# A change to a kernel

A Trainium2 kernel in Tile for eight cores. Each change is traced through the code before it is run; then its result is given, and at the end why.

## The inputs

From the reference program:

~~~python
kernel_name = 'mk_prb_d1_jaxref_r4_321df6'
_drawn_inputs = setup_float32
def setup_float32(seed: int=0):
    np.random.seed(seed)
    _w = jnp.asarray
    def _L0_attn_setup():
        import jax, jax.numpy as jnp
        import numpy as np
        NUM_HEADS = 16
        ROPE_BASE = 10000.0
        def _rotate_half(x):
            half = x.shape[-1] // 2
            x1, x2 = (x[..., :half], x[..., half:])
            return jnp.concatenate((-x2, x1), axis=-1)
        def _rope_cos_sin(seq_len, dim, dtype):
            inv_freq = 1.0 / ROPE_BASE ** (jnp.arange(0, dim, 2, dtype=jnp.float32) / dim)
            t = jnp.arange(seq_len, dtype=jnp.float32)
            freqs = jnp.einsum('i,j->ij', t, inv_freq)
            emb = jnp.concatenate((freqs, freqs), axis=-1)
            return (emb.astype(dtype), None)
        key = jax.random.key(0)
        k1, k2, k3 = jax.random.split(key, 3)
        B, S, D = (4, 256, 512)
        return {'hidden_states': jax.random.normal(k1, (B, S, D), dtype=jnp.float32), 'w_qkv': jax.random.normal(k2, (3 * D, D), dtype=jnp.float32) * 0.02, 'b_qkv': jax.random.normal(k3, (3 * D,), dtype=jnp.float32) * 0.02}
    _L0_attn_in = _L0_attn_setup()
    def _L0_ffn_setup():
        import jax, jax.numpy as jnp
        import numpy as np
        GROUP_SIZE = 64
        def ternary_quant(w_fp32, g=GROUP_SIZE):
            w = w_fp32.astype(jnp.bfloat16)
            w_g = w.reshape(-1, g)
            scale = jnp.clip(jnp.mean(jnp.abs(w_g), axis=-1, keepdims=True), 1e-08, None)
            q = jnp.clip(jnp.round(w_g / scale), -1, 1)
            w_hat = (q * scale).reshape(w.shape)
            return w + jax.lax.stop_gradient(w_hat - w)
        def rms_norm(x):
            eps = jnp.finfo(x.dtype).eps.astype(jnp.float32)
            xf = x.astype(jnp.float32)
            inv = jax.lax.rsqrt(jnp.mean(xf * xf, axis=-1, keepdims=True) + eps)
            return (xf * inv).astype(x.dtype)
        key = jax.random.key(0)
        k1, k2, k3 = jax.random.split(key, 3)
        B, S, D = (2, 512, 512)
        H = 4 * D
        x = jax.random.normal(k1, (B, S, D), dtype=jnp.float32).astype(jnp.bfloat16)
        w_gate_up = jax.random.normal(k2, (2 * H, D), dtype=jnp.float32) * 0.02
        w_proj = jax.random.normal(k3, (D, H), dtype=jnp.float32) * 0.02
        return {'x': x, 'w_gate_up': w_gate_up, 'w_proj': w_proj}
    _L0_ffn_in = _L0_ffn_setup()
    _d = {'L0_attn_hidden_states': _L0_attn_in['hidden_states'], 'L0_attn_w_qkv': _L0_attn_in['w_qkv'], 'L0_attn_b_qkv': _L0_attn_in['b_qkv'], 'L0_ffn_w_gate_up': _L0_ffn_in['w_gate_up'], 'L0_ffn_w_proj': _L0_ffn_in['w_proj']}
    _x0 = _d['L0_attn_hidden_states']
    _d['L0_attn_hidden_states'] = jax.random.normal(jax.random.fold_in(jax.random.key(0), 1), (1, 4096, 512), dtype=_x0.dtype)
    del _x0
    return _d
def setup_float32(seed=0):
    import zlib
    import numpy as np
    out = dict(_drawn_inputs(seed))
    spreads = {}
    factors = {'L0_attn_w_qkv': 2.983, 'L0_attn_b_qkv': 3.284}
    for name, (base, spread) in spreads.items():
        noise = np.random.default_rng([zlib.crc32(name.encode()), seed]).standard_normal(out[name].shape)
        drawn = base * np.exp(spread * noise) if base else spread * noise
        out[name] = jnp.asarray(drawn.astype(out[name].dtype))
    for name, factor in factors.items():
        out[name] = (out[name] * factor).astype(out[name].dtype)
    return out
def setup_inputs():
    return {k: jnp.asarray(v).astype(jnp.bfloat16) for k, v in setup_float32(0).items()}
~~~

## The kernel

This version passes the check below. Parts that the changes do not touch are left out, as marked.

~~~python
import math
import numpy as np
import concourse.bass as bass
from concourse import mybir
F32 = mybir.dt.float32
BF = mybir.dt.bfloat16
I32 = mybir.dt.int32
ALU = mybir.AluOpType
ACT = mybir.ActivationFunctionType
AX = mybir.AxisListType
ENG = mybir.EngineType
GROUPS = [list(range(8))]
EIGHT = ("core_a", "core_b", "hbm")
S, D, HD = 4096, 512, 32
SCALE = 1.0 / math.sqrt(HD)
TOP = 86.0
PAIR_LIMIT = (TOP / SCALE) ** 2 * 0.97
VS = 2.0 ** -20
L_LOW, L_HIGH, L_FLOOR = VS * math.exp(-50.0), VS * math.exp(TOP - 0.5), 1e-32
MAGIC = 12582912.0
LN_EPS = 1e-5
RMS_EPS = float(np.finfo(np.float32).eps)
# ... lines 23 to 29 left out
def rope_tables():
# ... lines 31 to 35 left out
    return np.tile(c, (4, 1)).astype(np.float32), np.tile(s, (4, 1)).astype(np.float32)
def kernel(tc, ins, outs):
# ... lines 38 to 47 left out
    bones_d = nc.inline_tensor(np.kron(np.eye(4), np.ones((32, 1))).astype(ml_dtypes.bfloat16), name="bones")
    PSUM = bass.MemoryType.PSUM
    with (
        tc.tile_pool(name="const", bufs=1) as cp,
        tc.tile_pool(name="work", bufs=2) as wk,
        tc.tile_pool(name="pp", bufs=6) as ppool,
        tc.tile_pool(name="psS", bufs=3, space=PSUM) as psS,
        tc.tile_pool(name="psV", bufs=1, space=PSUM) as psV,
        tc.tile_pool(name="psF", bufs=1, space=PSUM) as psF,
        tc.tile_pool(name="scratch", bufs=1, space=bass.MemoryType.DRAM) as dp,
    ):
        xT = [cp.tile([128, 8, 4, 128], BF, name=f"xT{i}") for i in range(4)]
        orecv = [xT[s // 2][:, 4 * (s % 2):4 * (s % 2) + 4].rearrange("p r k t -> p (r k t)").rearrange("p (r f) -> p r f", r=8)
                 for s in range(8)]
        wgu = cp.tile([128, 4, 8, 4, 128], BF, name="wgu")
        wp = cp.tile([128, 8, 2, 512], BF, name="wp")
        frecv = [cp.tile([128, 8, 64], BF, name=f"frecv{i}") for i in range(4)]
        fsend = [cp.tile([128, 8, 64], BF, name=f"fsend{i}") for i in range(4)]
        QK = cp.tile([128, S], BF, name="QK")
        KQ = cp.tile([128, S], BF, name="KQ")
        V = cp.tile([128, 32, 2, 33], BF, name="V")
        hT = cp.tile([128, 16, 512], BF, name="hT")
        xn, gu_raw, gu_q, guT = (hT[:, 4 * a:4 * a + 4, :] for a in range(4))
        mine = cp.tile([128, 4, 4, 128], BF, name="mine")
        xt = cp.tile([128, 4, 512], BF, name="xt")
        attn = cp.tile([128, 8, 256], BF, name="attn")
        qk_d = dp.tile([128, S], BF, name="qk_d")
        wp_raw = cp.tile([128, 4, 256], BF, name="wp_raw")
        wp_q = cp.tile([128, 4, 256], BF, name="wp_q")
        wpT = cp.tile([128, 2, 512], BF, name="wpT")
        ident = cp.tile([128, 128], BF, name="ident")
        bones = cp.tile([128, 4], BF, name="bones")
        wq_raw = cp.tile([128, 512], BF, name="wq_raw")
        wv_raw = cp.tile([64, 512], BF, name="wv_raw")
        wA = cp.tile([128, 4, 128], BF, name="wA")
        wV = cp.tile([128, 4, 64], BF, name="wV")
        bqk = cp.tile([128, 1], BF, name="bqk")
        bcol = cp.tile([128, 1], F32, name="bcol")
        bv = cp.tile([1, 64], BF, name="bv")
        bvrow = cp.tile([1, 512], BF, name="bvrow")
        mhalf = cp.tile([128, 4], F32, name="mhalf")
        cmask = cp.tile([128, 2, 128], F32, name="cmask")
        onesrow = cp.tile([1, 128], BF, name="onesrow")
        ones32 = cp.tile([128, 128], F32, name="ones32")
        ssacc = cp.tile([128, 512], F32, name="ssacc")
        rr = cp.tile([128, 4], F32, name="rr")
        rstd = cp.tile([128, 4], F32, name="rstd")
        kp = cp.tile([1, 2], F32, name="kp")
        run = cp.tile([1, 1], F32, name="run")
        lall = cp.tile([128, 64], F32, name="lall")
        gfin = cp.tile([128, 1], F32, name="gfin")
        cnt = cp.tile([128, 1], I32, name="cnt")
        order = tc.manual_schedule()
# ... lines 101 to 112 left out
        def load_cs(i):
            cs[i] = wk.tile([128, 2, 1024], BF, name="cs")
# ... lines 115 to 126 left out
        warm = cp.tile([1, 1], F32, name="warm")
# ... lines 128 to 137 left out
        with coll as cc:
            def gather(sem, dst, src, dst_tile):
                inc = cc.remote_dma_broadcast_einops(dst, src, remote_sem=cc.sems[sem], repeat="R p f -> S p R f")
                cc.wait_inc(cc.sems[sem], inc, acquire=[dst_tile])
            tq = psS.tile([128, 4, 128], BF, name="tq", tag="S")
            for kd in range(4):
                nc.tensor.transpose(tq[:, kd, :], wq_raw[:, 128 * kd:128 * kd + 128], ident[:])
            tv = psS.tile([128, 4, 64], BF, name="tv", tag="S")
# ... lines 146 to 150 left out
            def ln_stats(i):
                st = wk.tile([128, 6], F32, name="st")
                mv = wk.tile([128, 2], F32, name="mv", bufs=4)
                nc.vector.bn_stats(st[:], xt[:, i, :])
                nc.vector.bn_aggr(mv[:], st[:])
                nc.vector.tensor_scalar(mv[:, 1:2], mv[:, 1:2], LN_EPS, None, op0=ALU.add)
                nc.gpsimd.tensor_tensor(rstd[:, i:i + 1], mv[:, 1:2], mhalf[:, 0:1], op=ALU.pow)
                mvs.append(mv)
            def ln_apply(i):
                nc.vector.tensor_scalar(xn[:, i, :], xt[:, i, :], mvs[i][:, 0:1], rstd[:, i:i + 1],
                                        op0=ALU.subtract, op1=ALU.mult)
                tp = psS.tile([128, 4, 128], BF, name="tp", tag="S")
                for kd in range(4):
                    nc.tensor.transpose(tp[:, kd, :], xn[:, i, 128 * kd:128 * kd + 128], ident[:])
                nc.scalar.copy(mine[:, i, :, :], tp[:])
            def send_x(i):
                gather(i, xT[i][:].rearrange("p r k t -> p r (k t)"), mine[:, i, :, :].rearrange("p k t -> p (k t)"), xT[i][:])
            quant = {}
            def quant_a(key, raw, qt, n):
                g = n // 64
                src = raw.rearrange("p (g e) -> p g e", e=64)
                sc = cp.tile([128, g], F32, name=f"sc{key}")
                scb = cp.tile([128, g], BF, name=f"scb{key}")
                inv = cp.tile([128, g], F32, name=f"inv{key}")
                nc.vector.tensor_reduce(sc[:], src, axis=AX.X, op=ALU.add, apply_absolute_value=True)
                nc.vector.tensor_scalar(scb[:], sc[:], 1.0 / 64, 1e-8, op0=ALU.mult, op1=ALU.max)
                nc.vector.reciprocal(inv[:], scb[:])
                q = qt.rearrange("p (g e) -> p g e", e=64)
                nc.gpsimd.tensor_tensor(q, src, inv[:].unsqueeze(2).to_broadcast([128, g, 64]), op=ALU.mult)
                quant[key] = (qt, q, scb, g)
            def quant_b(key):
                qt, q, scb, g = quant[key]
                nc.vector.tensor_scalar(qt, qt, MAGIC, MAGIC, op0=ALU.add, op1=ALU.subtract)
                nc.vector.tensor_scalar(qt, qt, 1.0, -1.0, op0=ALU.min, op1=ALU.max)
                nc.gpsimd.tensor_tensor(q, q, scb[:].unsqueeze(2).to_broadcast([128, g, 64]), op=ALU.mult)
            def gu_send(m):
                tw = psF.tile([128, 4, 128], BF, name="tw", tag="F")
                for kd in range(4):
                    nc.tensor.transpose(tw[:, kd, :], gu_q[:, m, 128 * kd:128 * kd + 128], ident[:])
                dst = guT[:, m, :].rearrange("p (k t) -> p k t", k=4)
                nc.scalar.copy(dst, tw[:])
                gather(4 + m, wgu[:, m].rearrange("p r k t -> p r (k t)"), guT[:, m, :], wgu[:, m])
            def wp_send():
                for hb in range(2):
                    tw = psF.tile([128, 4, 128], BF, name="tw", tag="F")
                    for m in range(4):
                        nc.tensor.transpose(tw[:, m, :], wp_q[:, m, 128 * hb:128 * hb + 128], ident[:])
                    nc.vector.tensor_copy(wpT[:, hb, :], tw[:].rearrange("p m t -> p (m t)"))
                gather(8, wp[:].rearrange("p r k t -> p r (k t)"), wpT[:].rearrange("p k t -> p (k t)"), wp[:])
            raws, qbs, sqs, mxs, shs, t1s, qks = {}, {}, {}, {}, {}, {}, {}
            def qk_mm(j, pool, tag, on_act=False):
                i, r0 = j // 2, 4 * (j % 2)
                if j % 2 == 0:
                    qbs[i] = wk.tile([128, 1024], BF, name="qb")
                    sqs[i] = wk.tile([128, 1024], BF, name="sq", bufs=1)
                    shs[i] = wk.tile([128, 1024], BF, name="sh", bufs=1)
                    t1s[i] = wk.tile([128, 1024], BF, name="t1", bufs=1)
                    raws[i] = wk.tile([128, 1024], BF, name="raw")
                c = slice(512 * (j % 2), 512 * (j % 2) + 512)
                ps = pool.tile([128, 512], F32, name="ps", tag=tag)
                for kd in range(4):
                    nc.tensor.matmul(ps[:], wA[:, kd, :], xT[i][:, r0:r0 + 4, kd, :], start=kd == 0, stop=kd == 3)
                if on_act:
                    nc.scalar.activation(qbs[i][:, c], ps[:], ACT.Identity, bias=bcol[:, 0:1])
                    nc.scalar.activation(sqs[i][:, c], ps[:], ACT.Square, bias=bcol[:, 0:1])
                else:
                    nc.vector.tensor_scalar(qbs[i][:, c], ps[:], bcol[:, 0:1], None, op0=ALU.add)
            def square(i, c0, c1):
                nc.gpsimd.tensor_tensor(sqs[i][:, c0:c1], qbs[i][:, c0:c1], qbs[i][:, c0:c1], op=ALU.mult)
            def rope_cos(i, c0, c1, eng):
                eng.tensor_tensor(t1s[i][:, c0:c1], qbs[i][:, c0:c1], cs[i][:, 0, c0:c1], op=ALU.mult)
            def rope_sh(i, c0, c1):
                nc.vector.stream_shuffle(shs[i][:, c0:c1], qbs[i][:, c0:c1], [(a + 16) % 32 for a in range(32)])
            def rope_sin(i, c0, c1):
                nc.vector.tensor_tensor(shs[i][:, c0:c1], shs[i][:, c0:c1], cs[i][:, 1, c0:c1], op=ALU.mult)
            def rope_add(i, c0, c1):
                nc.vector.tensor_tensor(raws[i][:, c0:c1], t1s[i][:, c0:c1], shs[i][:, c0:c1], op=ALU.add)
                if c1 == 1024:
# ... lines 229 to 238 left out
            def v_chunk(i, pool, tag, on_act=False):
                ps = pool.tile([128, 8, 64], F32, name="ps", tag=tag)
                nc.tensor.matmul(ps[:].rearrange("p r f -> p (r f)"), onesrow[:], bvrow[:], start=True, stop=False, skip_group_check=True)
                for r in range(8):
                    for kd in range(4):
                        nc.tensor.matmul(ps[:, r, :], xT[i][:, r, kd, :], wV[:, kd, :], start=False, stop=kd == 3, skip_group_check=True)
                dst, src = V[:, 8 * i:8 * i + 8, :, 0:32], ps[:].rearrange("p r (h d) -> p r h d", h=2)
                if on_act:
                    nc.scalar.copy(dst, src)
                else:
                    nc.vector.tensor_copy(dst, src)
            gates = {}
            def norm1(j):
                ps = psF.tile([4, 512], F32, name="ps", tag="F")
                nc.tensor.matmul(ps[:], bones[:], sqs[j // 2][:, 512 * (j % 2):512 * (j % 2) + 512], start=True, stop=True)
                if j % 2 == 0:
                    mxs[j // 2] = wk.tile([4, 2, 4], BF, name="mx")
                nc.vector.tensor_reduce(mxs[j // 2][:, j % 2, :], ps[:].rearrange("p (b t) -> p b t", b=4), axis=AX.X, op=ALU.max)
            def norm2_ops(i):
                ps = psF.tile([1, 4, 8], F32, name="ps", tag="F")
                q = wk.tile([1, 2, 8], F32, name="row")
                k1, k2, k3, k4 = (wk.tile([1, 2, 9], F32, name=f"kp{a}") for a in range(4))
                pr = wk.tile([1, 2, 8], F32, name="pr")
                rm = wk.tile([1, 1], F32, name="rm")
                gt = wk.tile([1, 1], BF, name="gt")
                gates[i] = gt
                def shift(dst, src, n):
                    def f():
                        nc.vector.tensor_copy(dst[:, :, 0:n], src[:, :, 0:n])
                        nc.vector.tensor_tensor(dst[:, :, n:9], src[:, :, n:9], src[:, :, 0:9 - n], op=ALU.max)
                    return f
                def start():
                    for g in range(4):
                        nc.tensor.matmul(ps[:, g, :], ident[0:4, g:g + 1], mxs[i][:].rearrange("p c b -> p (c b)"), start=True, stop=True)
                    nc.vector.tensor_copy(k1[:, :, 1:9], ps[:, 2:4, :])
                    nc.vector.tensor_copy(k1[:, :, 0], kp[:])
                    nc.vector.tensor_copy(q[:], ps[:, 0:2, :])
                def last():
                    nc.vector.tensor_copy(kp[:], k1[:, :, 8])
                    nc.vector.tensor_tensor(run[:], run[:], rm[:], op=ALU.max)
                    nc.vector.tensor_scalar(gt[:], run[:], PAIR_LIMIT, None, op0=ALU.is_le)
                def prod():
                    nc.vector.tensor_tensor(pr[:], q[:], k1[:, :, 0:8], op=ALU.mult)
                    nc.vector.tensor_reduce(rm[:], pr[:].rearrange("p h b -> p (h b)"), axis=AX.X, op=ALU.max)
                return [start, shift(k2, k1, 1), shift(k3, k2, 2), shift(k4, k3, 4), shift(k1, k4, 8), prod, last]
            def norm2(i):
                for f in norm2_ops(i):
                    f()
            gbs = {}
            def norm3(i):
                ps = psF.tile([128, 1], F32, name="ps", tag="F")
                nc.tensor.matmul(ps[:], onesrow[:], gates[i][:], start=True, stop=True)
                gb = wk.tile([128, 1], F32, name="gb")
                nc.vector.tensor_copy(gb[:], ps[:])
                gbs[i] = gb
            def gate_qk(i, c0, c1, eng):
                sl = slice(1024 * i + c0, 1024 * i + c1)
                nc.vector.tensor_scalar(QK[:, sl], raws[i][:, c0:c1], gbs[i][:], None, op0=ALU.mult)
                swap(sl, eng)
            gates_m1 = {}
            def ffn_gate(k):
                m, r = k // 4, k % 4
                ps = psF.tile([128, 512], F32, name="ps", tag="F")
                for kd in range(4):
                    nc.tensor.matmul(ps[:], wgu[:, m, r, kd, :], mine[:, :, kd, :], start=kd == 0, stop=kd == 3)
                gc = wk.tile([128, 512], F32, name="gc")
                nc.vector.tensor_copy(gc[:], ps[:])
                gates_m1[k] = gc
            def ffn_act(k):
                gc = gates_m1[k]
                th = wk.tile([128, 512], F32, name="th")
                nc.scalar.activation(th[:], gc[:], ACT.Tanh, scale=0.5)
                m1 = th
                nc.vector.scalar_tensor_tensor(m1[:], th[:], 1.0, gc[:], op0=ALU.add, op1=ALU.mult)
                gates_m1[k] = m1
            def ffn_up(k):
                m, r = k // 4, k % 4
                hi = 4 * r + m
                ps = psF.tile([128, 512], F32, name="ps", tag="F")
                for kd in range(4):
                    nc.tensor.matmul(ps[:], wgu[:, m, 4 + r, kd, :], mine[:, :, kd, :], start=kd == 0, stop=kd == 3)
                nc.vector.scalar_tensor_tensor(hT[:, hi, :], gates_m1[k][:], 0.5, ps[:], op0=ALU.mult, op1=ALU.mult)
                if k == 0:
                    nc.gpsimd.tensor_tensor(ssacc[:], hT[:, hi, :], hT[:, hi, :], op=ALU.mult)
                else:
                    hsq = wk.tile([128, 512], F32, name="hsq")
                    nc.gpsimd.tensor_tensor(hsq[:], hT[:, hi, :], hT[:, hi, :], op=ALU.mult)
                    nc.gpsimd.tensor_tensor(ssacc[:], ssacc[:], hsq[:], op=ALU.add)
            def ffn_ss():
                ps = psF.tile([128, 4], F32, name="ps", tag="F")
                for tt in range(4):
                    nc.tensor.matmul(ps[:, tt:tt + 1], ssacc[:, 128 * tt:128 * tt + 128], ones32[:, 0:1], start=True, stop=True)
                ssm = wk.tile([128, 4], F32, name="ssm")
                nc.vector.tensor_scalar(ssm[:], ps[:], 1.0 / 2048, RMS_EPS, op0=ALU.mult, op1=ALU.add)
                nc.gpsimd.tensor_tensor(rr[:], ssm[:], mhalf[:], op=ALU.pow)
            proj_ps = {}
            def ffn_proj(tt, part):
                if part == 0:
                    proj_ps[tt] = psF.tile([128, 512], F32, name="ps", tag="F")
                ps = proj_ps[tt]
                for m in range(4 * part, 4 * part + 4):
                    nc.tensor.matmul(ps[:], hT[:, m, 128 * tt:128 * tt + 128], wp[:, m // 2, m % 2, :], start=m == 0, stop=m == 15)
                if part == 3:
                    nc.vector.scalar_tensor_tensor(fsend[tt][:], ps[:].rearrange("p (s f) -> p s f", s=8), rr[:, tt:tt + 1],
                                                   xt[:, tt, :].rearrange("p (s f) -> p s f", s=8), op0=ALU.mult, op1=ALU.add)
                    inc = cc.remote_dma_broadcast_einops(frecv[tt][:], fsend[tt][:], remote_sem=cc.sems[9 + tt], rearrange="R p S f -> S p R f")
                    cc.wait_inc(cc.sems[9 + tt], inc, acquire=[frecv[tt][:]])
            units = []
            for s in range(8):
# ... lines 348 to 352 left out
            def segs(u):
                s, kind, kb = u
                if kind in ("full", "A"):
                    return [(kb, 0, 0)]
                if kind == "B":
                    return [(kb, 1, 0), (kb + 2, 3, 384)]
                return [(kb, 2, 0)]
            def scores(ns, after_first=None):
                tiles = {}
                for n in ns:
                    u = units[n]
                    s = u[0]
                    g = 64 * (n % 2)
                    kt, qt = (KQ, QK) if g == 0 else (QK, KQ)
                    ps = psS.tile([128, 2, 512], F32, name="sc", tag="S")
                    tiles[n] = ps
                    for h in range(2):
                        p0 = g + 32 * h
                        for kb, qb, col in segs(u):
                            w = 128 * (4 - qb)
                            nc.tensor.matmul(ps[:, h, col:col + w], kt[p0:p0 + 32, 128 * kb:128 * kb + 128],
                                             qt[p0:p0 + 32, 512 * s + 128 * qb:512 * s + 512],
                                             start=True, stop=True, tile_position=(p0, 0))
                for n in ns:
                    u = units[n]
                    ps = tiles[n]
                    if u[1] != "full":
                        for kb, qb, col in segs(u):
                            blk = ps[:, :, col:col + 128]
                            nc.vector.scalar_tensor_tensor(blk, blk, TOP / SCALE, cmask[:], op0=ALU.min, op1=ALU.add)
                    P = ppool.tile([128, 2, 512], BF, name="P")
                    w = 256 if u[1] == "C" else 512
                    nc.scalar.activation(P[:, :, 0:w], ps[:, :, 0:w], ACT.Exp, scale=SCALE)
                    probs[n] = P
                    if after_first is not None:
                        after_first()
                        after_first = None
            acc = {}
            def pv(n):
                u = units[n]
                s = u[0]
                P = probs.pop(n)
                first = s not in acc
                if first:
                    acc[s] = psV.tile([128, 4, 2, 33], F32, name="acc")
                a = acc[s]
                done = n == last[s]
                for kb, qb0, col in segs(u):
                    for h in range(2):
                        for qb in range(qb0, 4):
                            c = col + 128 * (qb - qb0)
                            nc.tensor.matmul(a[:, qb, h, :], P[:, h, c:c + 128], V[:, kb, h, :],
                                             start=first, stop=(done and h == 1 and qb == 3), skip_group_check=True)
                            first = False
                if s == 7 and u[1] == "C":
                    nc.vector.tensor_copy(lall[:, 56:64].rearrange("p (q h) -> p q h", q=4), a[:, :, :, 32])
                if done:
                    av = wk.tile([128, 4, 2, 33], F32, name="av")
                    nc.vector.tensor_copy(av[:], a[:])
                    l = av[:, :, :, 32]
                    if s < 7:
                        nc.vector.tensor_copy(lall[:, 8 * s:8 * s + 8].rearrange("p (q h) -> p q h", q=4), l)
                    rl = wk.tile([128, 4, 2, 1], F32, name="rl")
                    nc.vector.tensor_scalar(rl[:, :, :, 0], l, L_FLOOR, None, op0=ALU.max)
                    nc.vector.reciprocal(rl[:], rl[:])
                    if s == 7:
                        nc.vector.tensor_scalar(rl[:], rl[:], gfin[:], None, op0=ALU.mult)
                    nc.vector.tensor_tensor(attn[:, s, :].rearrange("p (q h d) -> p q h d", q=4, h=2), av[:, :, :, 0:32],
                                            rl[:].to_broadcast([128, 4, 2, 32]), op=ALU.mult)
            def flag():
                lm = wk.tile([128, 2], F32, name="lm")
                nc.vector.tensor_reduce(lm[:, 0:1], lall[:], axis=AX.X, op=ALU.min)
                nc.vector.tensor_reduce(lm[:, 1:2], lall[:], axis=AX.X, op=ALU.max)
                nc.vector.tensor_scalar(lm[:, 0:1], lm[:, 0:1], L_LOW, None, op0=ALU.is_lt)
                nc.vector.tensor_scalar(lm[:, 1:2], lm[:, 1:2], L_HIGH, None, op0=ALU.is_gt)
                nv = wk.tile([1, 1], F32, name="nv")
                nc.vector.tensor_scalar(nv[:], run[:], PAIR_LIMIT, None, op0=ALU.is_gt)
                ps = psF.tile([128, 1], F32, name="ps", tag="F")
                nc.tensor.matmul(ps[:], ones32[:], lm[:, 0:1], start=True, stop=False)
                nc.tensor.matmul(ps[:], ones32[:], lm[:, 1:2], start=False, stop=False)
                nc.tensor.matmul(ps[:], ones32[0:1, :], nv[:], start=False, stop=True)
                nc.vector.tensor_copy(cnt[:], ps[:])
                nc.vector.tensor_scalar(gfin[:], ps[:], 0.5, None, op0=ALU.is_lt)
            def safe_path():
                qa = hT[0:32].rearrange("p (h a) b -> p h (a b)", h=2)
                ka = wp[0:32].rearrange("p (h a) k b -> p h (a k b)", h=2)
                flat = wgu[:].rearrange("p m r k t -> p (m r k t)")
                sc = flat[:, 0:8192].bitcast(F32)
                P = flat[:, 8192:12288]
                PT = flat[:, 12288:16384].rearrange("p (k t) -> p k t", k=32)
                for h in range(2):
                    nc.sync.dma_start(out=qa[:, h, :], in_=qk_d[32 * h:32 * h + 32, :])
                    nc.sync.dma_start(out=ka[:, h, :], in_=qk_d[64 + 32 * h:96 + 32 * h, :])
                kidx = mine[:].rearrange("p i k t -> p (i k t)").bitcast(F32)
                mk = xt[:].rearrange("p i c -> p (i c)").bitcast(F32)
                qidx = wk.tile([128, 4], F32, name="qidx", bufs=1)
                nc.gpsimd.iota(kidx, pattern=[[1, 1024]], base=0, channel_multiplier=0, allow_small_or_imprecise_dtypes=True)
                nc.gpsimd.iota(qidx[:], pattern=[[-1024, 4]], base=0, channel_multiplier=1, allow_small_or_imprecise_dtypes=True)
                av_ = attn[:].rearrange("p s f -> p (s f)")
                with tc.For_i(0, 32, 1) as qb:
                    for h in range(2):
                        p0 = 32 * h
                        for c in range(4):
                            ps = psS.tile([128, 2, 512], F32, name="sc", tag="S")
                            for e in range(2):
                                k0 = 1024 * c + 512 * e
                                nc.tensor.matmul(ps[:, e, :], qa[:, h, bass.ds(qb * 128, 128)], ka[:, h, k0:k0 + 512], start=True, stop=True)
                            nc.vector.tensor_scalar(mk, kidx, qidx[:, c:c + 1], -1e30, op0=ALU.is_gt, op1=ALU.mult)
                            nc.vector.scalar_tensor_tensor(sc[:, 1024 * c:1024 * c + 1024], ps[:].rearrange("p e f -> p (e f)"), SCALE,
                                                           mk, op0=ALU.mult, op1=ALU.add)
                        mxr = wk.tile([128, 1], F32, name="mxr")
                        nc.vector.tensor_reduce(mxr[:], sc, axis=AX.X, op=ALU.max)
                        nc.vector.tensor_scalar(mxr[:], mxr[:], -1.0, None, op0=ALU.mult)
                        nc.scalar.activation(P, sc, ACT.Exp, bias=mxr[:])
                        for c in range(4):
                            tp = psS.tile([128, 8, 128], BF, name="tp", tag="S")
                            for e in range(8):
                                nc.tensor.transpose(tp[:, e, :], P[:, 1024 * c + 128 * e:1024 * c + 128 * e + 128], ident[:])
                            nc.vector.tensor_copy(PT[:, 8 * c:8 * c + 8, :], tp[:])
                        o = psF.tile([128, 33], F32, name="o", tag="F")
                        for k in range(32):
                            nc.tensor.matmul(o[:], PT[:, k, :], V[:, k, h, :], start=k == 0, stop=k == 31)
                        rl = wk.tile([128, 1], F32, name="rlf")
                        nc.vector.reciprocal(rl[:], o[:, 32:33])
                        nc.vector.tensor_scalar(av_[:, bass.ds(qb * 64 + p0, 32)], o[:, 0:32], rl[:], None, op0=ALU.mult)
                    nc.vector.tensor_scalar(qidx[:], qidx[:], 128.0, None, op0=ALU.add)
                nc.vector.tensor_tensor(frecv[3][:, 4:8, :], frecv[3][:, 4:8, :], attn[:, 7, :].rearrange("p (q f) -> p q f", q=4), op=ALU.add)
            def finish(s):
                i, r0 = s // 2, 4 * (s % 2)
                fin = wk.tile([128, 256], BF, name="fin", bufs=5)
                nc.vector.tensor_tensor(fin[:].rearrange("p (q f) -> p q f", q=4), attn[:, s, :].rearrange("p (q f) -> p q f", q=4),
                                        frecv[i][:, r0:r0 + 4, :], op=ALU.add)
                gather(12 + 1 + s, orecv[s], fin[:], orecv[s])
# ... lines 486 to 491 left out
            scratch = psS.tile([128, 512], F32, name="scratch", tag="S")
            def qa_(m):
                quant_a(f"g{m}", gu_raw[:, m, :], gu_q[:, m, :], 512)
# ... lines 495 to 504 left out
            nc.vector.tensor_scalar(bvrow[:].rearrange("p (r f) -> p r f", r=8), bv[:].unsqueeze(1).to_broadcast([1, 8, 64]), VS, None, op0=ALU.mult)
# ... lines 506 to 515 left out
            qk_mm(0, psS, "S", True)
            qk_mm(1, psS, "S", True)
# ... lines 518 to 520 left out
            v_chunk(0, psS, "S", True)
# ... lines 522 to 537 left out
            scores([0, 1])
            gate_qk(0, 512, 1024, nc.vector)
            qk_mm(2, psF, "F")
            scores([2])
            square(1, 0, 512)
            qk_mm(3, psF, "F")
# ... lines 544 to 552 left out
            def step1():
                v_chunk(1, psF, "F")
                quant_b("g1")
                rope_sin(1, 0, 1024)
                qa_(2)
# ... lines 558 to 574 left out
            def qk_pair(i, part):
                if part == 0:
                    qk_mm(2 * i, psF, "F")
                    square(i, 0, 512)
                else:
                    qk_mm(2 * i + 1, psF, "F")
                    square(i, 512, 1024)
                    rope_sh(i, 0, 1024)
                    rope_cos(i, 0, 1024, nc.vector)
# ... lines 584 to 591 left out
            for tok in (["f"] * 3 + ["q4", "q5", "v2"] + ["f"] * 7 + ["q6", "q7", "v3"] + ["f"] * 6 + ["ss"]
# ... lines 593 to 596 left out
                elif tok[0] == "v":
                    seq.append(("v", int(tok[1]), lambda i=int(tok[1]): v_chunk(i, psF, "F")))
# ... lines 599 to 631 left out
            for b, ns in enumerate(pairs, start=1):
                if pend_act is not None:
                    scores(ns, lambda k=pend_act: ffn_act(k))
                    pend_act = None
                else:
                    scores(ns)
                for f in aux.get(b, []):
                    f()
# ... lines 640 to 644 left out
                if b in main:
                    kind, j, f = main[b]
                    f()
                    if kind == "gate":
                        pend_act = j
# ... lines 650 to 656 left out
                if checked and sent < 7:
# ... lines 658 to 672 left out
~~~

## The check

Each version is built for the chip and then run in the instruction-level simulator with its race detector on. The run must end, and the outputs must be finite and agree with the reference within bounds. A version can fail by a data race, a semaphore race, a deadlock, NaN or inf, wrong values, a read of memory that it has not written, or a refusal by the build. The simulator fills memory that was never written with NaN and refuses most reads of bytes that still belong to an earlier tile. Tile gives a tile its slot at its first write; tiles of one tag take their slots in the order in which the code first writes them, while other ready work may be reordered; a deadlock over slots is found when the kernel is built.

## Change 1, to the kernel above

~~~diff
--- before.py
+++ after.py
@@ -84,7 +84,7 @@
         bqk = cp.tile([128, 1], BF, name="bqk")
         bcol = cp.tile([128, 1], F32, name="bcol")
         bv = cp.tile([1, 64], BF, name="bv")
-        bvrow = cp.tile([1, 512], BF, name="bvrow")
+        bvrow = cp.tile([1, 256], BF, name="bvrow")
         mhalf = cp.tile([128, 4], F32, name="mhalf")
         cmask = cp.tile([128, 2, 128], F32, name="cmask")
         onesrow = cp.tile([1, 128], BF, name="onesrow")
@@ -97,6 +97,23 @@
         lall = cp.tile([128, 64], F32, name="lall")
         gfin = cp.tile([128, 1], F32, name="gfin")
         cnt = cp.tile([128, 1], I32, name="cnt")
+        fbank = psF.tile([128, 2, 256], F32, name="fbank")
+        turn = [0]
+        class Half:
+            def __init__(self, shape, dt):
+                turn[0] ^= 1
+                v = fbank[:, turn[0], :]
+                if dt is BF:
+                    v = v.bitcast(BF)
+                n = 1
+                for a in shape[1:]:
+                    n *= a
+                v = v[0:shape[0], 0:n]
+                if len(shape) == 3:
+                    v = v.rearrange("p (a b) -> p a b", a=shape[1])
+                self.ap = v
+            def __getitem__(self, key):
+                return self.ap[key]
         order = tc.manual_schedule()
         order.__enter__()
         pid = nc.sync.partition_id()
@@ -184,7 +201,7 @@
                 nc.vector.tensor_scalar(qt, qt, 1.0, -1.0, op0=ALU.min, op1=ALU.max)
                 nc.gpsimd.tensor_tensor(q, q, scb[:].unsqueeze(2).to_broadcast([128, g, 64]), op=ALU.mult)
             def gu_send(m):
-                tw = psF.tile([128, 4, 128], BF, name="tw", tag="F")
+                tw = Half([128, 4, 128], BF)
                 for kd in range(4):
                     nc.tensor.transpose(tw[:, kd, :], gu_q[:, m, 128 * kd:128 * kd + 128], ident[:])
                 dst = guT[:, m, :].rearrange("p (k t) -> p k t", k=4)
@@ -192,13 +209,13 @@
                 gather(4 + m, wgu[:, m].rearrange("p r k t -> p r (k t)"), guT[:, m, :], wgu[:, m])
             def wp_send():
                 for hb in range(2):
-                    tw = psF.tile([128, 4, 128], BF, name="tw", tag="F")
+                    tw = Half([128, 4, 128], BF)
                     for m in range(4):
                         nc.tensor.transpose(tw[:, m, :], wp_q[:, m, 128 * hb:128 * hb + 128], ident[:])
                     nc.vector.tensor_copy(wpT[:, hb, :], tw[:].rearrange("p m t -> p (m t)"))
                 gather(8, wp[:].rearrange("p r k t -> p r (k t)"), wpT[:].rearrange("p k t -> p (k t)"), wp[:])
             raws, qbs, sqs, mxs, shs, t1s, qks = {}, {}, {}, {}, {}, {}, {}
-            def qk_mm(j, pool, tag, on_act=False):
+            def qk_mm(j, on_act=False):
                 i, r0 = j // 2, 4 * (j % 2)
                 if j % 2 == 0:
                     qbs[i] = wk.tile([128, 1024], BF, name="qb")
@@ -207,14 +224,21 @@
                     t1s[i] = wk.tile([128, 1024], BF, name="t1", bufs=1)
                     raws[i] = wk.tile([128, 1024], BF, name="raw")
                 c = slice(512 * (j % 2), 512 * (j % 2) + 512)
-                ps = pool.tile([128, 512], F32, name="ps", tag=tag)
-                for kd in range(4):
-                    nc.tensor.matmul(ps[:], wA[:, kd, :], xT[i][:, r0:r0 + 4, kd, :], start=kd == 0, stop=kd == 3)
                 if on_act:
+                    ps = psS.tile([128, 512], F32, name="ps", tag="S")
+                    for kd in range(4):
+                        nc.tensor.matmul(ps[:], wA[:, kd, :], xT[i][:, r0:r0 + 4, kd, :], start=kd == 0, stop=kd == 3)
                     nc.scalar.activation(qbs[i][:, c], ps[:], ACT.Identity, bias=bcol[:, 0:1])
                     nc.scalar.activation(sqs[i][:, c], ps[:], ACT.Square, bias=bcol[:, 0:1])
-                else:
-                    nc.vector.tensor_scalar(qbs[i][:, c], ps[:], bcol[:, 0:1], None, op0=ALU.add)
+                    return
+                for e in range(2):
+                    ps = Half([128, 256], F32)
+                    for kd in range(4):
+                        nc.tensor.matmul(ps[:], wA[:, kd, :], xT[i][:, r0 + 2 * e:r0 + 2 * e + 2, kd, :], start=kd == 0, stop=kd == 3)
+                    c0 = 512 * (j % 2) + 256 * e
+                    nc.vector.tensor_scalar(qbs[i][:, c0:c0 + 256], ps[:], bcol[:, 0:1], None, op0=ALU.add)
+                    if e == 0:
+                        yield
             def square(i, c0, c1):
                 nc.gpsimd.tensor_tensor(sqs[i][:, c0:c1], qbs[i][:, c0:c1], qbs[i][:, c0:c1], op=ALU.mult)
             def rope_cos(i, c0, c1, eng):
@@ -236,26 +260,35 @@
                 else:
                     eng.tensor_copy(KQ[0:64, sl], QK[64:128, sl])
                     eng.tensor_copy(KQ[64:128, sl], QK[0:64, sl])
-            def v_chunk(i, pool, tag, on_act=False):
-                ps = pool.tile([128, 8, 64], F32, name="ps", tag=tag)
-                nc.tensor.matmul(ps[:].rearrange("p r f -> p (r f)"), onesrow[:], bvrow[:], start=True, stop=False, skip_group_check=True)
-                for r in range(8):
-                    for kd in range(4):
-                        nc.tensor.matmul(ps[:, r, :], xT[i][:, r, kd, :], wV[:, kd, :], start=False, stop=kd == 3, skip_group_check=True)
-                dst, src = V[:, 8 * i:8 * i + 8, :, 0:32], ps[:].rearrange("p r (h d) -> p r h d", h=2)
-                if on_act:
-                    nc.scalar.copy(dst, src)
-                else:
-                    nc.vector.tensor_copy(dst, src)
+            def v_chunk(i, on_act=False):
+                for e in range(2):
+                    if on_act:
+                        ps = psS.tile([128, 4, 64], F32, name="ps", tag="S")
+                    else:
+                        ps = Half([128, 4, 64], F32)
+                    nc.tensor.matmul(ps[:].rearrange("p r f -> p (r f)"), onesrow[:], bvrow[:], start=True, stop=False, skip_group_check=True)
+                    for r in range(4):
+                        for kd in range(4):
+                            nc.tensor.matmul(ps[:, r, :], xT[i][:, 4 * e + r, kd, :], wV[:, kd, :], start=False, stop=kd == 3, skip_group_check=True)
+                    dst = V[:, 8 * i + 4 * e:8 * i + 4 * e + 4, :, 0:32]
+                    src = ps[:].rearrange("p r (h d) -> p r h d", h=2)
+                    if on_act:
+                        nc.scalar.copy(dst, src)
+                    else:
+                        nc.vector.tensor_copy(dst, src)
+                    if e == 0:
+                        yield
             gates = {}
             def norm1(j):
-                ps = psF.tile([4, 512], F32, name="ps", tag="F")
-                nc.tensor.matmul(ps[:], bones[:], sqs[j // 2][:, 512 * (j % 2):512 * (j % 2) + 512], start=True, stop=True)
                 if j % 2 == 0:
                     mxs[j // 2] = wk.tile([4, 2, 4], BF, name="mx")
-                nc.vector.tensor_reduce(mxs[j // 2][:, j % 2, :], ps[:].rearrange("p (b t) -> p b t", b=4), axis=AX.X, op=ALU.max)
+                for e in range(2):
+                    ps = Half([4, 256], F32)
+                    c0 = 512 * (j % 2) + 256 * e
+                    nc.tensor.matmul(ps[:], bones[:], sqs[j // 2][:, c0:c0 + 256], start=True, stop=True)
+                    nc.vector.tensor_reduce(mxs[j // 2][:, j % 2, 2 * e:2 * e + 2], ps[:].rearrange("p (b t) -> p b t", b=2), axis=AX.X, op=ALU.max)
             def norm2_ops(i):
-                ps = psF.tile([1, 4, 8], F32, name="ps", tag="F")
+                ps = Half([1, 4, 8], F32)
                 q = wk.tile([1, 2, 8], F32, name="row")
                 k1, k2, k3, k4 = (wk.tile([1, 2, 9], F32, name=f"kp{a}") for a in range(4))
                 pr = wk.tile([1, 2, 8], F32, name="pr")
@@ -286,7 +319,7 @@
                     f()
             gbs = {}
             def norm3(i):
-                ps = psF.tile([128, 1], F32, name="ps", tag="F")
+                ps = Half([128, 1], F32)
                 nc.tensor.matmul(ps[:], onesrow[:], gates[i][:], start=True, stop=True)
                 gb = wk.tile([128, 1], F32, name="gb")
                 nc.vector.tensor_copy(gb[:], ps[:])
@@ -298,11 +331,14 @@
             gates_m1 = {}
             def ffn_gate(k):
                 m, r = k // 4, k % 4
-                ps = psF.tile([128, 512], F32, name="ps", tag="F")
-                for kd in range(4):
-                    nc.tensor.matmul(ps[:], wgu[:, m, r, kd, :], mine[:, :, kd, :], start=kd == 0, stop=kd == 3)
                 gc = wk.tile([128, 512], F32, name="gc")
-                nc.vector.tensor_copy(gc[:], ps[:])
+                for e in range(2):
+                    ps = Half([128, 256], F32)
+                    for kd in range(4):
+                        nc.tensor.matmul(ps[:], wgu[:, m, r, kd, :], mine[:, 2 * e:2 * e + 2, kd, :], start=kd == 0, stop=kd == 3)
+                    nc.vector.tensor_copy(gc[:, 256 * e:256 * e + 256], ps[:])
+                    if e == 0:
+                        yield
                 gates_m1[k] = gc
             def ffn_act(k):
                 gc = gates_m1[k]
@@ -314,10 +350,14 @@
             def ffn_up(k):
                 m, r = k // 4, k % 4
                 hi = 4 * r + m
-                ps = psF.tile([128, 512], F32, name="ps", tag="F")
-                for kd in range(4):
-                    nc.tensor.matmul(ps[:], wgu[:, m, 4 + r, kd, :], mine[:, :, kd, :], start=kd == 0, stop=kd == 3)
-                nc.vector.scalar_tensor_tensor(hT[:, hi, :], gates_m1[k][:], 0.5, ps[:], op0=ALU.mult, op1=ALU.mult)
+                for e in range(2):
+                    ps = Half([128, 256], F32)
+                    for kd in range(4):
+                        nc.tensor.matmul(ps[:], wgu[:, m, 4 + r, kd, :], mine[:, 2 * e:2 * e + 2, kd, :], start=kd == 0, stop=kd == 3)
+                    c = slice(256 * e, 256 * e + 256)
+                    nc.vector.scalar_tensor_tensor(hT[:, hi, c], gates_m1[k][:, c], 0.5, ps[:], op0=ALU.mult, op1=ALU.mult)
+                    if e == 0:
+                        yield
                 if k == 0:
                     nc.gpsimd.tensor_tensor(ssacc[:], hT[:, hi, :], hT[:, hi, :], op=ALU.mult)
                 else:
@@ -325,22 +365,29 @@
                     nc.gpsimd.tensor_tensor(hsq[:], hT[:, hi, :], hT[:, hi, :], op=ALU.mult)
                     nc.gpsimd.tensor_tensor(ssacc[:], ssacc[:], hsq[:], op=ALU.add)
             def ffn_ss():
-                ps = psF.tile([128, 4], F32, name="ps", tag="F")
+                ps = Half([128, 4], F32)
                 for tt in range(4):
                     nc.tensor.matmul(ps[:, tt:tt + 1], ssacc[:, 128 * tt:128 * tt + 128], ones32[:, 0:1], start=True, stop=True)
                 ssm = wk.tile([128, 4], F32, name="ssm")
                 nc.vector.tensor_scalar(ssm[:], ps[:], 1.0 / 2048, RMS_EPS, op0=ALU.mult, op1=ALU.add)
                 nc.gpsimd.tensor_tensor(rr[:], ssm[:], mhalf[:], op=ALU.pow)
+                yield
             proj_ps = {}
             def ffn_proj(tt, part):
-                if part == 0:
-                    proj_ps[tt] = psF.tile([128, 512], F32, name="ps", tag="F")
-                ps = proj_ps[tt]
-                for m in range(4 * part, 4 * part + 4):
-                    nc.tensor.matmul(ps[:], hT[:, m, 128 * tt:128 * tt + 128], wp[:, m // 2, m % 2, :], start=m == 0, stop=m == 15)
+                for q in range(2):
+                    e, m0 = part // 2, 8 * (part % 2) + 4 * q
+                    if m0 == 0:
+                        proj_ps[tt] = Half([128, 256], F32)
+                    ps = proj_ps[tt]
+                    for m in range(m0, m0 + 4):
+                        nc.tensor.matmul(ps[:], hT[:, m, 128 * tt:128 * tt + 128], wp[:, m // 2, m % 2, 256 * e:256 * e + 256],
+                                         start=m == 0, stop=m == 15)
+                    if q == 0:
+                        yield
+                if part % 2:
+                    nc.vector.scalar_tensor_tensor(fsend[tt][:, 4 * e:4 * e + 4, :], ps[:].rearrange("p (s f) -> p s f", s=4), rr[:, tt:tt + 1],
+                                                   xt[:, tt, 256 * e:256 * e + 256].rearrange("p (s f) -> p s f", s=4), op0=ALU.mult, op1=ALU.add)
                 if part == 3:
-                    nc.vector.scalar_tensor_tensor(fsend[tt][:], ps[:].rearrange("p (s f) -> p s f", s=8), rr[:, tt:tt + 1],
-                                                   xt[:, tt, :].rearrange("p (s f) -> p s f", s=8), op0=ALU.mult, op1=ALU.add)
                     inc = cc.remote_dma_broadcast_einops(frecv[tt][:], fsend[tt][:], remote_sem=cc.sems[9 + tt], rearrange="R p S f -> S p R f")
                     cc.wait_inc(cc.sems[9 + tt], inc, acquire=[frecv[tt][:]])
             units = []
@@ -357,7 +404,7 @@
                 if kind == "B":
                     return [(kb, 1, 0), (kb + 2, 3, 384)]
                 return [(kb, 2, 0)]
-            def scores(ns, after_first=None):
+            def scores(ns):
                 tiles = {}
                 for n in ns:
                     u = units[n]
@@ -375,13 +422,15 @@
                                              start=True, stop=True, tile_position=(p0, 0))
                 for n in ns:
                     u = units[n]
-                    ps = tiles[n]
                     if u[1] != "full":
                         for kb, qb, col in segs(u):
-                            blk = ps[:, :, col:col + 128]
+                            blk = tiles[n][:, :, col:col + 128]
                             nc.vector.scalar_tensor_tensor(blk, blk, TOP / SCALE, cmask[:], op0=ALU.min, op1=ALU.add)
+                return tiles
+            def exps(tiles, after_first=None):
+                for n, ps in tiles.items():
                     P = ppool.tile([128, 2, 512], BF, name="P")
-                    w = 256 if u[1] == "C" else 512
+                    w = 256 if units[n][1] == "C" else 512
                     nc.scalar.activation(P[:, :, 0:w], ps[:, :, 0:w], ACT.Exp, scale=SCALE)
                     probs[n] = P
                     if after_first is not None:
@@ -427,7 +476,7 @@
                 nc.vector.tensor_scalar(lm[:, 1:2], lm[:, 1:2], L_HIGH, None, op0=ALU.is_gt)
                 nv = wk.tile([1, 1], F32, name="nv")
                 nc.vector.tensor_scalar(nv[:], run[:], PAIR_LIMIT, None, op0=ALU.is_gt)
-                ps = psF.tile([128, 1], F32, name="ps", tag="F")
+                ps = Half([128, 1], F32)
                 nc.tensor.matmul(ps[:], ones32[:], lm[:, 0:1], start=True, stop=False)
                 nc.tensor.matmul(ps[:], ones32[:], lm[:, 1:2], start=False, stop=False)
                 nc.tensor.matmul(ps[:], ones32[0:1, :], nv[:], start=False, stop=True)
@@ -469,7 +518,7 @@
                             for e in range(8):
                                 nc.tensor.transpose(tp[:, e, :], P[:, 1024 * c + 128 * e:1024 * c + 128 * e + 128], ident[:])
                             nc.vector.tensor_copy(PT[:, 8 * c:8 * c + 8, :], tp[:])
-                        o = psF.tile([128, 33], F32, name="o", tag="F")
+                        o = Half([128, 33], F32)
                         for k in range(32):
                             nc.tensor.matmul(o[:], PT[:, k, :], V[:, k, h, :], start=k == 0, stop=k == 31)
                         rl = wk.tile([128, 1], F32, name="rlf")
@@ -489,6 +538,9 @@
                         r = 512 * s + 128 * qb
                         nc.sync.dma_start(out=out[0, r:r + 128, :].rearrange("p (r f) -> p r f", r=8),
                                           in_=orecv[s][:, :, 64 * qb:64 * qb + 64])
+            def drain(g):
+                for _ in g:
+                    pass
             scratch = psS.tile([128, 512], F32, name="scratch", tag="S")
             def qa_(m):
                 quant_a(f"g{m}", gu_raw[:, m, :], gu_q[:, m, :], 512)
@@ -502,7 +554,7 @@
             ln_stats(3)
             ln_apply(2)
             nc.vector.tensor_copy(bcol[:], bqk[:])
-            nc.vector.tensor_scalar(bvrow[:].rearrange("p (r f) -> p r f", r=8), bv[:].unsqueeze(1).to_broadcast([1, 8, 64]), VS, None, op0=ALU.mult)
+            nc.vector.tensor_scalar(bvrow[:].rearrange("p (r f) -> p r f", r=4), bv[:].unsqueeze(1).to_broadcast([1, 4, 64]), VS, None, op0=ALU.mult)
             ln_apply(3)
             send_x(2)
             for _ in range(8):
@@ -513,12 +565,12 @@
             nc.gpsimd.affine_select(out=cmask[:], in_=cmask[:], pattern=[[0, 2], [1, 128]], compare_op=ALU.is_ge,
                                     fill=-1.0e5, base=0, channel_multiplier=-1)
             qa_(0)
-            qk_mm(0, psS, "S", True)
-            qk_mm(1, psS, "S", True)
+            drain(qk_mm(0, True))
+            drain(qk_mm(1, True))
             rope_cos(0, 0, 512, nc.gpsimd)
             norm1(0)
             norm1(1)
-            v_chunk(0, psS, "S", True)
+            drain(v_chunk(0, True))
             rope_sh(0, 0, 512)
             rope_sh(0, 512, 1024)
             quant_b("g0")
@@ -535,12 +587,12 @@
             gu_send(0)
             norm3(0)
             gate_qk(0, 0, 512, nc.vector)
-            scores([0, 1])
+            exps(scores([0, 1]))
             gate_qk(0, 512, 1024, nc.vector)
-            qk_mm(2, psF, "F")
-            scores([2])
+            drain(qk_mm(2))
+            exps(scores([2]))
             square(1, 0, 512)
-            qk_mm(3, psF, "F")
+            drain(qk_mm(3))
             rope_sh(1, 0, 512)
             rope_cos(1, 0, 512, nc.vector)
             square(1, 512, 1024)
@@ -551,7 +603,7 @@
             pv(0)
             pv(1)
             def step1():
-                v_chunk(1, psF, "F")
+                drain(v_chunk(1))
                 quant_b("g1")
                 rope_sin(1, 0, 1024)
                 qa_(2)
@@ -573,11 +625,10 @@
             aux = {}
             seq = []
             def qk_pair(i, part):
+                yield from qk_mm(2 * i + part)
                 if part == 0:
-                    qk_mm(2 * i, psF, "F")
                     square(i, 0, 512)
                 else:
-                    qk_mm(2 * i + 1, psF, "F")
                     square(i, 512, 1024)
                     rope_sh(i, 0, 1024)
                     rope_cos(i, 0, 1024, nc.vector)
@@ -595,7 +646,7 @@
                     j = int(tok[1])
                     seq.append(("qk", j, lambda j=j: qk_pair(j // 2, j % 2)))
                 elif tok[0] == "v":
-                    seq.append(("v", int(tok[1]), lambda i=int(tok[1]): v_chunk(i, psF, "F")))
+                    seq.append(("v", int(tok[1]), lambda i=int(tok[1]): v_chunk(i)))
                 elif tok == "f":
                     k = sum(1 for e in seq if e[0] == "gate")
                     seq.append(("gate", k, lambda k=k: ffn_gate(k)))
@@ -629,24 +680,17 @@
             stored = 0
             pend_act = None
             flag_b = None
+            tiles = scores(pairs[0])
             for b, ns in enumerate(pairs, start=1):
-                if pend_act is not None:
-                    scores(ns, lambda k=pend_act: ffn_act(k))
-                    pend_act = None
-                else:
-                    scores(ns)
-                for f in aux.get(b, []):
-                    f()
+                exps(tiles, pend_act)
+                pend_act = None
                 for n in queue:
                     pv(n)
                     if units[n][0] == 7 and units[n][1] == "C":
                         flag_b = max(b + 1, end_main)
                 queue = ns
-                if b in main:
-                    kind, j, f = main[b]
+                for f in aux.get(b, []):
                     f()
-                    if kind == "gate":
-                        pend_act = j
                 if flag_b == b:
                     flag()
                 if not checked and flag_b is not None and b > flag_b and b >= end_main:
@@ -654,6 +698,16 @@
                     cv = nc.values_load(cnt[0:1, 0:1], min_val=0, max_val=1000)
                     with tc.If(cv > 0):
                         safe_path()
+                kind, j, f = main.get(b, (None, None, None))
+                if f is not None:
+                    g = f()
+                    next(g)
+                if b < len(pairs):
+                    tiles = scores(pairs[b])
+                if f is not None:
+                    drain(g)
+                    if kind == "gate":
+                        pend_act = lambda j=j: ffn_act(j)
                 if checked and sent < 7:
                     finish(sent)
                     sent += 1
~~~

### Trace

1. Hunks in order.
- `bvrow` becomes `[1, 256]`.
- `fbank`, a `[128, 2, 256]` F32 tile of pool psF, replaces every tag-"F" tile. `Half` hands out its two 1 KiB halves in turn.
- `gu_send`, `wp_send`, `norm1`, `norm2_ops`, `norm3`, `flag` and the `o` of `safe_path` take a `Half`.
- `qk_mm`, `v_chunk`, `ffn_gate`, `ffn_up`, `ffn_ss`, `ffn_proj` and `qk_pair` become generators, most working in 256-column pieces.
- `scores` splits into `scores` (matmuls, mask) and `exps` (Exp, P).
- `drain` is added and the prologue calls are wrapped.
- The main loop is reordered: exps, pv, aux, flag, If, first part of main, next scores, rest of main.

2. Space and shapes. psS holds 3 tiles of 4 KiB, which is 6 banks. The acc tile takes 4*2*33*4 = 1056 B, one bank. `fbank` takes 2*256*4 = 2048 B, one bank. The total is 8 of 8. `Half([128, 4, 128], BF)` bitcasts 256 F32 to 512 BF, and n = 512 fills it. `[1, 4, 8]` takes 32 columns of partition 0, `[4, 256]` takes 256, and `[128, 33]` takes 33. Transposes still write BF from BF, in even unit-step runs on word boundaries. No printed line asks psF for another tag.

3. Do two engines meet in one bank? `norm1` e=0 has DVE reducing one half while the e=1 matmul writes the other. The Trainium skill's PSUM page makes any two engines on one bank and quadrant a collision, even on disjoint columns. Both halves are views of one tile, `fbank`, and Tile serializes same-bank pairs of two engines within a tensor. This covers ACT in `gu_send` as well. The race is closed by all halves being one tensor.

4. Half indexing. `qk_mm(2)`, e=0 reads `xT[1][:, 0:2, kd, :]`, 256 columns, into `qbs[1][:, 0:256]`; e=1 reads r 2:4 into 256:512. `qk_mm(3)` ends at 1024. `v_chunk(1)`, e=1 reads r 4..7 and writes V[:, 12:16]; `bvrow` has 4*64 = 256 values, written with r=4. `norm1(1)`, e=1 writes `mxs[0][:, 1, 2:4]` from b=2 blocks of 128. `ffn_gate` e=1 reads `mine[:, 2:4, kd, :]` for columns 256:512, and `ffn_up` uses the same slice c of m1 and hT. All bytes formerly written are still written.

5. `ffn_proj`. Part 0: m0 = 0 then 4, a new `Half` at m0 = 0. Part 1: m0 = 8 then 12, stop at m = 15, then evacuation to `fsend[tt][:, 0:4, :]`. Part 2: e=1, m0 = 0, another `Half`. Part 3 closes, fills 4:8, and sends. Both fsend halves precede the remote DMA. `rr` is now read at part 1, after the "ss" token, which stands ahead of projection work in the token list as far as it is printed.

6. Accumulation state. The PSUM page says a `first_mm` matmul clears the written bits of the whole 2 KiB bank on its quadrants. A `start=True` in one half while the other half's group is open would make its next matmul overwrite. Which groups stay open across other work? `qk_mm`, `ffn_gate`, `ffn_up` and `v_chunk` close theirs before each yield: stop at kd == 3. `ffn_proj` keeps one open over a yield and over the next block.

7. What runs while it is open? At the yield only `scores(pairs[b])` runs, which writes psS banks. Between blocks come exps, pv (psV), aux and flag. In the former code psF had one "F" slot, held by `proj_ps[tt]` from part 0 to the read in part 3. An "F" tile first written between parts would have waited on matmuls behind it on the tensor queue, so that passing version places no aux or main use there. Aux(b) still precedes main(b), and the main order is kept, so that exclusion carries over.

8. The exception is `flag`, which moved from behind main(b) to in front of it. `flag_b = max(b + 1, end_main)`. If `end_main` is the block of the last main item, flag's `start=True` falls between parts 2 and 3 of tt = 3. Part 3's m = 8 matmul would then overwrite the sum of m = 0..7. If `end_main` is one past it, flag follows everything. The definition of `end_main` is left out. The test `b >= end_main` in front of `safe_path` fits a first block without main, but fits the other reading too. This stays open.

9. `safe_path` itself: it needs `b > flag_b`, and flag_b is at least `end_main`, so no main item remains under either reading. Its `o` groups of 32 matmuls run start to stop in one half, and the copies precede the next group. The If stands after exps and before the next scores, so no score tile waits across it.

10. Generators. `next(g)` meets a yield in each printed kind: `qk_pair` through `yield from` with on_act false, `ffn_ss` at its end, `ffn_proj` at q == 0. Prologue calls are drained. `ffn_gate` sets `gates_m1[k]` after its yield, in `drain(g)`, ahead of `pend_act` in the next block's exps; `ffn_up` follows that. Steps 2 to 4 are left out.

11. psS slots. `scores(pairs[0])` takes two of three slots, and exps(1) on ACT releases them. `scores(pairs[1])` is issued after those Exps, so its second tile waits only on earlier work. No printed main item allocates "S" between scores and exps. P tiles: two queued plus two new, within 6. No cycle appears.

12. Data order of the early scores. Scores for block b+1 still follow aux(b), and only the later half of main(b) now comes behind. For "qk" that half writes qbs, sqs, shs and t1s in the printed lines, not QK or KQ. Does aux now follow a pv that needs it? The aux-side V write visible is `v_chunk(1)`, blocks 8 to 15, first used at s = 2. Units 3 to 9 of s = 1 come ahead of kb = 8, so several blocks separate them if step1 sits in an early aux entry.

13. Weighing. The only visible route to failure is step 8: flag clearing bits under the last projection group, giving wrong values (or a group check refusing it). It hangs on an unseen definition. The riskiest new access is the shared bank of open projection groups, closed elsewhere by the old one-slot ordering. The forecast leans to a pass, with wrong values as the alternative.

Verdict before the run: it passes the check (chance of passing: 64 in 100).

### Result

The version passed the check.

## Why change 1 passed

A near version deadlocked:

~~~text
concourse.bass_interp.DeadlockException: Deadlock detected!
Tile sc_3094 (needed by I-3074, BassTileConditionalBlock from kernel.py::709) is waiting for a slot of tag 'S' of pool 'psS' (bufs=3); only 2 of that tag's slots are held (by sc_3054, sc_3057), but this control-flow block can't start until as many are free as its body uses.
If the tiles on a line above must be live at the same time, raise bufs= for their tag or give some of them another tag.
Core 0, ins I-3295, InstTensorTensor from kernel.py::532 deadlocked waiting for instruction I-3291, InstTensorScalarPtr from kernel.py::526 to complete in instruction I-3295
[cut]
~~~

From that version to this one:

~~~diff
--- before.py
+++ after.py
@@ -692,4 +692,11 @@
                 for f in aux.get(b, []):
                     f()
+                if flag_b == b:
+                    flag()
+                if not checked and flag_b is not None and b > flag_b and b >= end_main:
+                    checked = True
+                    cv = nc.values_load(cnt[0:1, 0:1], min_val=0, max_val=1000)
+                    with tc.If(cv > 0):
+                        safe_path()
                 kind, j, f = main.get(b, (None, None, None))
                 if f is not None:
@@ -702,11 +709,4 @@
                     if kind == "gate":
                         pend_act = lambda j=j: ffn_act(j)
-                if flag_b == b:
-                    flag()
-                if not checked and flag_b is not None and b > flag_b and b >= end_main:
-                    checked = True
-                    cv = nc.values_load(cnt[0:1, 0:1], min_val=0, max_val=1000)
-                    with tc.If(cv > 0):
-                        safe_path()
                 if checked and sent < 7:
                     finish(sent)
~~~

The easiest place to break was the `tc.If` around `safe_path()`. Splitting `scores` from `exps` leaves the next block's two score tiles in tag "S" of psS from `tiles = scores(pairs[b])` until `exps(tiles, pend_act)` at the top of the following block. `safe_path` writes tag-"S" tiles itself (`sc` and `tp`).

The deciding rule comes from the message: a control-flow block "can't start until as many are free as its body uses". In the near version the If followed `scores(pairs[b])`. `sc_3054` and `sc_3057` held two of three slots, and the Exps that release them stood behind the If. Only one slot was free for a body that, by the message, needs more, so `BassTileConditionalBlock` and the Exps waited on each other.

In the passing version the If stands after `exps(tiles, pend_act)` and before `scores(pairs[b])`. Every score tile then has its Exp ahead of the If, and all three slots can come free. The kernel before the change was protected differently: its `scores(ns)` issued matmuls and Exps in one call, so no score tile was pending when the If came after the main item.

On a chip. No chip run of this version is shown, and a pass in the simulator leaves that open.

The trace in hindsight. The forecast was right. Step 9 decided it: "The If stands after exps and before the next scores, so no score tile waits across it"; step 11 adds the slot count. Step 13 nevertheless named the shared F bank as the riskiest access. Step 12 is too narrow in saying that "only the later half of main(b)" now comes behind the next scores: `finish(sent)` does too, harmlessly, since its printed lines write neither QK nor KQ.

Step 8 rested on the unseen `end_main`. The simulator follows PSUM's written-bits, so the pass settles that flag's `start=True` does not spoil an open projection group in this run; which reading of `end_main` holds stays unseen. The unit counts and step1's place in step 12, and the pair size in step 11, also rested on left-out lines. The two tiles held in the near run fit pairs of two.

To carry over. When a loop is pipelined so that a pool tile stays live from one iteration to the next, check every control-flow block between its write and its releasing read: if the body uses the same tag, enough slots must be free before the block starts.
